# A change to a kernel

A Trainium2 kernel in raw Bass. Each change is traced through the code before it is run; then its result is given, and at the end why.

## The inputs

The reference program's inputs, by name, type and shape:

~~~text
L0_attn_hidden_states: float32 [8, 256, 256]
L0_attn_Wq: float32 [192, 256]
L0_attn_Wk: float32 [192, 256]
L0_attn_Wv: float32 [384, 256]
L0_attn_Wb: float32 [6, 256]
L0_attn_Wa: float32 [6, 256]
L0_attn_A_log: float32 [6]
L0_attn_dt_bias: float32 [6]
L0_attn_conv_wq: float32 [192, 4]
L0_attn_conv_wk: float32 [192, 4]
L0_attn_conv_wv: float32 [384, 4]
L0_attn_Wg: float32 [384, 256]
L0_attn_norm_w: float32 [64]
L0_attn_Wo: float32 [256, 384]
L0_ffn_weight: float32 [256, 256]
L0_ffn_rram_variation: float32 [256, 256]
~~~

## The kernel

This version passes the check below. Parts that the changes do not touch are left out, as marked.

~~~python
from contextlib import ExitStack
import concourse.bass as bass
from concourse import mybir
ALU = mybir.AluOpType
ACT = mybir.ActivationFunctionType
AX = mybir.AxisListType
F32 = mybir.dt.float32
I32 = mybir.dt.int32
BF16 = mybir.dt.bfloat16
P = 128
B, T, HID = 8, 256, 256
H, DK, DV, TAPS = 6, 32, 64, 4
CH = 32
NC = T // CH
PAIRS = B // 2
G3 = 3
U = G3 * NC
TOK = 2 * T
TT = TOK // P
KT = HID // P
CONV_TILES, GATE_TILES = 6, 3
VTILE_LO, VTILE_HI, VTILE_B = 3, 4, 5
HALF = CH // 2
CONV_DEPTH = 4
SLOT = [(j + CONV_DEPTH - 1) % CONV_DEPTH for j in range(CONV_TILES)]
UH = U // 2
EPS_K = 1e-6
EPS_O = 1e-5 * DK
EPS_LN = 1e-5
TH_X, TH_W, SC_W = 0.33, 0.2, 0.6
RSQRT_MAGIC = 0x5F3759DF
C_QUARTER, C_REP, C_TRI, C_STRICT, C_ONES, C_IDENT = 0, 4, 132, 260, 388, 516
# ... lines 33 to 35 left out
        self.eng, self.sem, self.n = eng, sem, 0
    def counted(self, instruction):
        self.n += 1
        instruction.then_inc(self.sem, 1)
        return self.n
    def until(self, n):
        self.eng.wait_ge(self.sem, n)
    def __call__(self, instruction):
        self.until(self.counted(instruction))
def program(nc, x, x_t, w_proj, w_conv, w_ab, a_log, dt_bias, norm_w, w_out, w_ffn, w_rram, consts, out):
    ctx = ExitStack()
    with ctx:
        def sb(name, shape, dt=F32):
            return ctx.enter_context(nc.sbuf_tensor(name, shape, dt))
        def pb(name, shape, dt=F32):
            return ctx.enter_context(nc.psum_tensor(name, shape, dt))
        def sem(name):
            return ctx.enter_context(nc.semaphore(name))
        def view(flat, start, *sizes, dt=F32):
            n = 1
            for size in sizes:
                n *= size
            words = n if dt == F32 else n // 2
            v = flat[:, start:start + words]
            if dt != F32:
                v = v.bitcast(dt)
            names = "abcde"[:len(sizes)]
            return v.rearrange(f"p ({' '.join(names)}) -> p {' '.join(names)}",
                               **dict(zip(names[1:], sizes[1:])))
        cst = sb("cst", [P, C_END])
        xt = sb("xt", [P, KT, B * T])
# ... lines 67 to 73 left out
        wsplit = sb("wsplit", [P, 3, KT, HID], BF16)
# ... lines 75 to 142 left out
        (v_o, v_n), (r_o, r_n), (t_o, t_n) = ((t[:, 0:U], t[:, U:]) for t in (v_all, r_all, t_all))
        o_ch = view(conv_buf, 0, GATE_TILES, TOK)
        hid = view(hid_buf, 0, TT, HID)
        x1 = view(x1_buf, 0, TT, HID)
        res = x1
        pos = view(tok_buf, 0, TT, HID, dt=BF16)
        xq = view(tok_buf, TT * HID // 2, TT, HID, dt=BF16)
        xq_t = view(tok_buf, TT * HID, TT, KT, P, dt=BF16)
        stats = sb("stats", [P, TT, 6])
        mv = sb("mv", [P, TT, 2])
        y_out = hid
        UF = U // 2
        end_sq = raw[:, :, :, :].rearrange("p d b t -> p (d b t)")[:, 0:U * DV].rearrange(
            "p (g c v) -> p g c v", g=G3, c=NC)
        end_hid = v_tok[:, :, :, :, :].rearrange("p g c h v -> p (g c h v)")[:, 0:TT * HID].rearrange(
            "p (b s c) -> p b s c", b=2, s=2)
        end_x1 = kq[:, :, :, :].rearrange("p g k t -> p (g k t)")[:, 0:TT * HID].rearrange(
            "p (b s c) -> p b s c", b=2, s=2)
# ... lines 161 to 163 left out
        pj = pb("pj", [P, 2, 512])
        fr = pb("fr", [P, 3, 512])
        pc = pb("pc", [P, 512])
        po = pb("po", [P, 512])
        pg = pb("pg", [P, 512])
        y_bank = (pg, pj[:, 1, :])
        turn_bank = (fr[:, 2, :], pj[:, 0, :])
        ld_const, ld_conv, ld_x0, ld_x, ld_wproj, ld_wrest, ld_small, ld_wout, ld_res, hid_moved = (
            sem(n) for n in ("ld_const", "ld_conv", "ld_x0", "ld_x", "ld_wproj", "ld_wrest", "ld_small",
                             "ld_wout", "ld_res", "hid_moved"))
        zeroed, vec_own, act_own, ffn_ready = (sem(n) for n in ("zeroed", "vec_own", "act_own", "ffn_ready"))
        proj_done, tile_out, silu_done, kc_part, on_scaled = (
            sem(n) for n in ("proj_done", "tile_out", "silu_done", "kc_part", "on_scaled"))
# ... lines 177 to 186 left out
        x32_done, p_mm, p_done, merge_mm, tt_done, rv_done = (
            sem(n) for n in ("x32_done", "p_mm", "p_done", "merge_mm", "tt_done", "rv_done"))
        ks_mm, r_done, u_mm, u_done, s_mm, s_done, sdec_done, o_mm, o_out = (
            sem(n) for n in ("ks_mm", "r_done", "u_mm", "u_done", "s_mm", "s_done", "sdec_done", "o_mm",
                             "o_out"))
        gate_mm, gate_done = (sem(n) for n in ("gate_mm", "gate_done"))
        osq_done, on_done, og_done, y_mm, y_in, xq_done, xqt_mm, xqt_done, ffn_mm, ffn_in, out_done = (
            sem(n) for n in ("osq_done", "on_done", "og_done", "y_mm", "y_in", "xq_done", "xqt_mm",
                             "xqt_done", "ffn_mm", "ffn_in", "out_done"))
        end_x, end_squared, end_gated, end_y, end_ternary = (
            sem(n) for n in ("end_x", "end_squared", "end_gated", "end_y", "end_ternary"))
        end_turned, end_moved, end_ffn, end_out, end_stored = (
            sem(n) for n in ("end_turned", "end_moved", "end_ffn", "end_out", "end_stored"))
        N_SMALL = 4
        block = ctx.enter_context(nc.Block())
        def after(eng, semaphore, count, k, per_pair):
            eng.wait_ge(semaphore, k * per_pair + count)
# ... lines 204 to 215 left out
        def first(k):
            return k == 0
        def last(k):
            return k == PAIRS - 1
        @block.sync
        def _(sp):
# ... lines 222 to 225 left out
            sp.dma_start(nw[:, :], norm_w).then_inc(ld_small, 16)
            sp.dma_start(alog[:, :], a_log.to_broadcast([P, H])).then_inc(ld_small, 16)
            sp.dma_start(dtb[:, :], dt_bias.to_broadcast([P, H])).then_inc(ld_small, 16)
            sp.dma_start(xt[:, :, TOK:], x_t.rearrange("k p n -> p k n")[:, :, TOK:]).then_inc(ld_x, 16)
            sp.dma_start(wf[:, :, :], w_ffn.rearrange("k p n -> p k n")).then_inc(hid_moved, 16)
            sp.dma_start(wr[:, :, :], w_rram.rearrange("k p n -> p k n")).then_inc(hid_moved, 16)
            sp.dma_start(wout[:, :, :], w_out.rearrange("k p n -> p k n")).then_inc(ld_wout, 16)
            x_pairs = x.rearrange("(q b) t c -> q (b t) c", b=2)
            out_pairs = out.rearrange("(q b) t c -> q (b t) c", b=2)
            def load_residual(k):
                after(sp, on_scaled, 1, k, 1)
                sp.dma_start(res[:, :, :], x_pairs[k, :, :].rearrange(
                    "(n p) c -> p n c", p=P)).then_inc(ld_res, 16)
            def store(k):
                for n in range(2):
                    after(sp, out_done, n + 1, k, 2)
                    sp.dma_start(out_pairs[k, n * T:(n + 1) * T, :].rearrange(
                        "(n p) c -> p n c", p=P), y_out[:, 2 * n:2 * n + 2, :]).then_inc(hid_moved, 16)
            load_residual(0)
            for k in range(1, PAIRS - 1):
                load_residual(k)
                store(k - 1)
            sp.wait_ge(tt_done, 2 * PAIRS)
            sp.dma_start(end_x1.rearrange("p b s c -> p (b s) c"), x_pairs[PAIRS - 1, :, :].rearrange(
                "(n p) c -> p n c", p=P)).then_inc(end_x, 16)
            out_last = out_pairs[PAIRS - 1, :, :].rearrange("(b s p) c -> p b s c", b=2, s=2)
            store(PAIRS - 2)
            for s in range(2):
                sp.wait_ge(end_out, 2 * (s + 1))
                sp.dma_start(out_last[:, :, s, :], end_hid[:, :, s, :]).then_inc(end_stored, 16)
            sp.wait_ge(hid_moved, 16 * 2 * PAIRS)
            sp.wait_ge(end_stored, 32)
        @block.tensor
        def _(pe):
# ... lines 260 to 264 left out
            def project(k, j):
                if not first(k):
                    if j < 2:
                        after(pe, dexp_done, 0, k, 1)
                    if j == 1:
                        after(pe, y_in, 0, k - 1, 2)
                if not (first(k) and j < 2):
                    after(pe, tile_out, j - 1, k, CONV_TILES)
                for t in range(KT):
# ... lines 274 to 358 left out
                    mm = by_head(po[:, g * DV:(g + 1) * DV], a_t[:, k % 2, g * NC + c, :], u_sb[:, g, :],
                                 start=(c == 0 and g == 0), stop=True, skip_group_check=True)
                mm.then_inc(o_mm, 1)
            def project_out(k, part):
                if part == 0:
                    after(pe, og_done, GATE_TILES, k, GATE_TILES)
                for n in range(2 * part, 2 * part + 2):
                    for j in range(GATE_TILES):
                        mm = pe.matmul(y_bank[part][:, (n % 2) * HID:(n % 2 + 1) * HID],
                                       o_ch[:, j, n * P:(n + 1) * P], wout[:, j, :],
                                       start=(j == 0), stop=(j == GATE_TILES - 1))
                    if n % 2:
                        mm.then_inc(y_mm, 1)
            def feed_forward(k):
                after(pe, xq_done, 1, k, 1)
                after(pe, gate_done, GATE_TILES, k, GATE_TILES)
                for n in range(TT):
                    for t in range(KT):
                        mm = pe.transpose(pg[:, :].bitcast(BF16)[:, (n * KT + t) * P:(n * KT + t + 1) * P],
                                          xq[:, n, t * P:(t + 1) * P], identb[:, :])
                mm.then_inc(xqt_mm, 1)
            def feed_forward_products(k, part):
                if part == 0:
                    after(pe, xqt_done, 1, k, 1)
                    if not last(k):
                        after(pe, tt_done, 2, k + 1, 2)
                for n in range(2 * part, 2 * part + 2):
                    for t in range(KT):
                        for w in range(3):
                            mm = pe.matmul(fr[:, n // 2, (n % 2) * HID:(n % 2 + 1) * HID], xq_t[:, n, t, :],
                                           wsplit[:, w, t, :], start=(t == 0 and w == 0),
                                           stop=(t == KT - 1 and w == 2))
                    if n % 2:
                        mm.then_inc(ffn_mm, 1)
            def end_project_out(s):
                pe.wait_ge(end_gated, GATE_TILES * (s + 1))
                for b in range(2):
                    for j in range(GATE_TILES):
                        mm = pe.matmul(y_bank[s][:, b * HID:(b + 1) * HID],
                                       o_ch[:, j, b * T + s * P:b * T + (s + 1) * P], wout[:, j, :],
                                       start=(j == 0), stop=(j == GATE_TILES - 1))
                mm.then_inc(end_y, 1)
            def end_transposes(s):
                pe.wait_ge(end_ternary, s + 1)
                for b in range(2):
                    for t in range(KT):
                        mm = pe.transpose(turn_bank[s].bitcast(BF16)[:, (b * KT + t) * P:(b * KT + t + 1) * P],
                                          end_xq[:, b, s, t * P:(t + 1) * P], identb[:, :])
                mm.then_inc(end_turned, 1)
            def end_feed_forward(s):
                pe.wait_ge(end_moved, s + 1)
                for b in range(2):
                    for t in range(KT):
                        for w in range(3):
                            mm = pe.matmul(fr[:, s, b * HID:(b + 1) * HID],
                                           end_xq_t[:, s, (b * KT + t) * P:(b * KT + t + 1) * P],
                                           wsplit[:, w, t, :], start=(t == 0 and w == 0),
                                           stop=(t == KT - 1 and w == 2))
                mm.then_inc(end_ffn, 1)
            def turn(k, front, tail):
                if front and not first(k):
                    project(k + 1, 0)
# ... lines 421 to 500 left out
            turn(PAIRS - 1, False, True)
            end_project_out(0)
            end_project_out(1)
            end_transposes(0)
            end_feed_forward(0)
            end_transposes(1)
            end_feed_forward(1)
        @block.scalar
        def _(act):
            act.dma_start(wconv[:, :, :], w_conv.rearrange("j p m -> p j m")).then_inc(ld_conv, 16)
            act.dma_start(cst[:, :], consts).then_inc(ld_const, 16)
            def tile_out_of_psum(k, j):
                after(act, proj_done, j + 1, k, CONV_TILES)
                if not first(k) or j >= CONV_DEPTH:
                    after(act, silu_done, j + 1 - CONV_DEPTH if j >= CONV_DEPTH else 0, k, CONV_TILES)
                if not first(k) and j == 1:
                    after(act, y_mm, 0, k - 1, 2)
                bank = pj[:, j % 2, :].rearrange("p (b t) -> p b t", b=2)
                act.activation(raw[:, SLOT[j], :, TAPS - 1:], bank, ACT.Copy)
                act.activation(conv[:, SLOT[j], :, :], bank, ACT.Identity,
                               scale=wconv[:, j, TAPS - 1:TAPS]).then_inc(tile_out, 1)
            def silu(k, j):
                after(act, conv_done[j], 1, k, 1)
                if not first(k) and j < 3:
                    after(act, ga_mm, 0, k, G3)
                    after(act, kq_tok_done, 0, k, 1)
                if not first(k) and j >= 3:
                    after(act, v_tok_done, 0, k, 1)
                    if k > 1:
                        after(act, ffn_in, 0, k - 1, 2)
                A, N = slice(0, 64), slice(64, P)
                both = slice(0, P)
                moves = {
                    0: [(both, None, kq[:, 0:2, 1, :])],
                    1: [(both, None, kq[:, 0:2, 0, :])],
                    2: [(A, 0, kq[A, 2, 1, :]), (A, 1, kq[N, 2, 1, :]),
                        (N, 0, kq[A, 2, 0, :]), (N, 1, kq[N, 2, 0, :])],
                    3: [(both, None, v_ch[:, 0:2, 0, :])],
                    4: [(both, None, v_ch[:, 0:2, 1, :])],
                    5: [(A, 0, v_ch[A, 2, 0, :]), (A, 1, v_ch[N, 2, 0, :]),
                        (N, 0, v_ch[A, 2, 1, :]), (N, 1, v_ch[N, 2, 1, :])],
                }[j]
                for rows, b, dst in moves:
                    src = slice(0, 2) if b is None else b
                    e = act.activation(dst, conv[rows, SLOT[j], src, :], ACT.Silu)
                e.then_inc(silu_done, 1)
# ... lines 547 to 590 left out
            def o_square(k, front):
# ... lines 592 to 595 left out
                act.activation(o_sq.rearrange("p u v -> p (u v)"),
                               o_all[:, :, :, :].rearrange("p g c v -> p (g c v)"),
                               ACT.Square).then_inc(osq_done, 1)
            def end_square(s):
                act.wait_ge(o_out, (PAIRS - 1) * NC + (s + 1) * NC // 2)
                if s == 0:
                    act.wait_ge(merge_mm, 2 * PAIRS)
                chunks = slice(s * NC // 2, (s + 1) * NC // 2)
                act.activation(end_sq[:, :, chunks, :], o_all[:, :, chunks, :], ACT.Square).then_inc(end_squared, 1)
            def end_move(s):
                act.wait_ge(end_turned, s + 1)
# ... lines 607 to 612 left out
            def turn(k, front, tail):
                handoff(k, front)
                for c in range(NC):
                    if front and c == 2:
                        silu(k + 1, 2)
                    if front and c == 4:
                        square(k + 1)
                    if front and 6 <= c < 8:
                        gate_silu(k, c - 5)
                    if not front and 3 <= c < 6:
                        gate_silu(k, c - 3)
                    u_out(k, c)
                    if tail and c == 1:
                        ternary_out(k - 1)
                    if front and c == 0:
                        silu(k + 1, 0)
                    if front and c == 1:
                        silu(k + 1, 1)
                        tile_out_of_psum(k + 1, 3)
                    if front and c == 2:
                        tile_out_of_psum(k + 1, 4)
                        silu(k + 1, 3)
                    if front and c == 3:
                        silu(k + 1, 4)
                    o_out_of_psum(k, c)
                    if front and c == 5:
                        gate_silu(k, 0)
                    if not front and c == 3:
                        end_square(0)
                    if front and c == 0:
                        tile_out_of_psum(k + 1, 1)
                        tile_out_of_psum(k + 1, 2)
                    if front and c == 2:
                        tile_out_of_psum(k + 1, 5)
                    if front and c == 3:
                        exp_d(k + 1)
                        silu(k + 1, 5)
                    if front and c == 4:
                        after(act, v_tok_done, 1, k + 1, 1)
                if front:
                    o_square(k, front)
                else:
                    end_square(1)
            act.wait_ge(ld_conv, 16)
            act.wait_ge(zeroed, 1)
            for j in range(CONV_DEPTH):
# ... lines 659 to 734 left out
            def turn(k, front):
                for c in range(NC):
                    if 1 <= c < NC - 1:
                        decay_state(k, c)
                    if front and c == 2:
                        g_masked(k + 1)
                    if front and c == 4:
                        k_decayed(k + 1)
                        d_masked(k + 1)
                        c_masked(k + 1)
                if front:
                    v_scaled(k + 1)
# ... lines 747 to 756 left out
        def _(dve):
            own = OwnResults(dve, vec_own)
            x16_final = [0, 0]
            def rsqrt_estimate(y, v, t):
                own(dve.tensor_scalar(t.bitcast(I32), v.bitcast(I32), 1, None, ALU.logical_shift_right))
                own(dve.tensor_scalar(y.bitcast(I32), t.bitcast(I32), -1, RSQRT_MAGIC, ALU.mult, ALU.add))
            def rsqrt_newton(y, v, t):
                own(dve.tensor_tensor(t, y, y, ALU.mult))
                own(dve.scalar_tensor_tensor(out=t, in0=t, scalar=-0.5, in1=v, op0=ALU.mult, op1=ALU.mult))
                own(dve.scalar_tensor_tensor(out=y, in0=t, scalar=1.5, in1=y, op0=ALU.add, op1=ALU.mult))
            def rsqrt(y, v, t):
                rsqrt_estimate(y, v, t)
                for _ in range(3):
                    rsqrt_newton(y, v, t)
            def conv_taps(k, j):
                after(dve, tile_out, j + 1, k, CONV_TILES)
                for m in range(TAPS - 1):
                    d = SLOT[j]
                    e = dve.scalar_tensor_tensor(out=conv[:, d, :, :], in0=raw[:, d, :, m:m + T],
                                                 scalar=wconv[:, j, m:m + 1], in1=conv[:, d, :, :],
                                                 op0=ALU.mult, op1=ALU.add)
                    if m < TAPS - 2:
                        own(e)
                    else:
                        e.then_inc(conv_done[j], 1)
# ... lines 782 to 885 left out
            def inverse(k, n):
                after(dve, y32_done, 1, k, 1)
                after(dve, merge_mm, n + 1, k, 2)
                if not first(k):
                    after(dve, u_mm, 0, k, NC)
                units = slice(n * UH, (n + 1) * UH)
                dve.tensor_tensor(t_t[:, units, :], y32[:, units, :],
                                  fr[:, (2, 0)[n], 0:UH * CH].rearrange("p (u t) -> p u t", u=UH),
                                  ALU.subtract).then_inc(tt_done, 1)
            def handoff(k, front, tail):
                dve.tensor_scalar(eps_o[:, :, :], ss[:, :, 1, :], EPS_O, EPS_O * EPS_K, ALU.mult, ALU.add)
                if front:
                    conv_taps(k + 1, 0)
                if tail:
                    attention_sum(k - 1, 0)
                inverse(k, 0)
                if tail:
                    attention_sum(k - 1, 1)
                inverse(k, 1)
            def residual(k, c):
                if c > 0:
# ... lines 907 to 920 left out
            def head_norm(k, tail):
# ... lines 922 to 925 left out
                                             op0=ALU.mult, op1=ALU.add))
                if tail:
                    rsqrt(r_all[:, :], v_all[:, :], t_all[:, :])
                else:
                    rsqrt(r_o, v_o, t_o)
                units = o_all[:, :, :, :].rearrange("p g c v -> p (g c) v")
                dve.tensor_tensor(units, units, r_o.unsqueeze(2).to_broadcast([P, U, DV]),
                                  ALU.mult).then_inc(on_scaled, 1)
                after(dve, on_scaled, 1, k, 1)
                if not first(k):
# ... lines 936 to 946 left out
            def gated(k):
                after(dve, on_done, 1, k, 1)
                after(dve, gate_done, GATE_TILES, k, GATE_TILES)
                for j in range(GATE_TILES):
                    dve.scalar_tensor_tensor(out=o_ch[:, j, :], in0=o_ch[:, j, :], scalar=nw[:, j:j + 1],
                                             in1=gate[:, j, :], op0=ALU.mult, op1=ALU.mult).then_inc(og_done, 1)
            def moments(src):
                for n in range(TT):
                    read = own.counted(dve.bn_stats(stats[:, n, :], src[:, n, :]))
                own.until(read)
                for n in range(TT):
                    read = own.counted(dve.bn_aggr(mv[:, n, :], stats[:, n, :]))
                own.until(read)
                own(dve.tensor_scalar(v_n, mv[:, :, 1], EPS_LN, None, ALU.add))
            def normalize(src, dst, done):
                for n in range(TT):
                    e = dve.tensor_scalar(dst[:, n, :], src[:, n, :], mv[:, n, 0:1], r_n[:, n:n + 1],
                                          ALU.subtract, ALU.mult)
                    if done is None:
                        own(e)
                    elif n % 2:
                        e.then_inc(done, 1)
            def attention_sum(k, n):
                if n == 0:
                    dve.wait_ge(ld_res, (k + 1) * 16)
                    after(dve, hid_moved, 32, k, 32)
                after(dve, y_mm, n + 1, k, 2)
                dve.tensor_tensor(hid[:, 2 * n:2 * n + 2, :].rearrange("p n c -> p (n c)"), y_bank[n][:, :],
                                  res[:, 2 * n:2 * n + 2, :].rearrange("p n c -> p (n c)"),
                                  ALU.add).then_inc(y_in, 1)
            def first_norm(k):
                after(dve, y_in, 2, k, 2)
                moments(hid)
                rsqrt(r_n, v_n, t_n)
            def ternary(k):
                normalize(hid, x1, None)
                if not last(k):
                    after(dve, kg_done, 1, k + 1, 1)
                own(dve.tensor_scalar(pos[:, :, :], x1[:, :, :], TH_X, None, ALU.is_gt))
                dve.scalar_tensor_tensor(out=xq[:, :, :], in0=x1[:, :, :], scalar=-TH_X, in1=pos[:, :, :],
                                         op0=ALU.is_lt, op1=ALU.subtract).then_inc(xq_done, 1)
            def feed_forward_sum(k):
                for n in range(2):
                    after(dve, ffn_mm, n + 1, k, 2)
                    dve.tensor_tensor(hid[:, 2 * n:2 * n + 2, :].rearrange("p n c -> p (n c)"), fr[:, n, :],
                                      x1[:, 2 * n:2 * n + 2, :].rearrange("p n c -> p (n c)"),
                                      ALU.add).then_inc(ffn_in, 1)
            head_v, head_r = ([a[:, UF:U], a[:, 0:UF]] for a in (v_all, r_all))
            def end_head_sums(s):
                chunks = slice(s * NC // 2, (s + 1) * NC // 2)
                m = m_o[:, 0:UF].rearrange("p (g c) -> p g c", g=G3)
                dve.wait_ge(end_squared, s + 1)
                own(dve.tensor_reduce(m, end_sq[:, :, chunks, :], AX.X, ALU.add))
                own(dve.scalar_tensor_tensor(out=head_v[s].rearrange("p (g c) -> p g c", g=G3), in0=m,
                                             scalar=1.0 / DV, in1=eps_o[:, :, chunks], op0=ALU.mult, op1=ALU.add))
# ... lines 1002 to 1017 left out
            def end_gate(s):
                dve.wait_ge(gate_done, GATE_TILES * PAIRS)
                for j in range(GATE_TILES):
                    o_half, g_half = (a[:, j, :].rearrange("p (b s t) -> p b s t", b=2, s=2)[:, :, s, :]
                                      for a in (o_ch, gate))
                    dve.scalar_tensor_tensor(out=o_half, in0=o_half, scalar=nw[:, j:j + 1], in1=g_half,
                                             op0=ALU.mult, op1=ALU.mult).then_inc(end_gated, 1)
            def end_factors(s):
                for b in range(2):
                    e = own.counted(dve.bn_stats(stats[:, b, :], end_hid[:, b, s, :]))
                own.until(e)
                for b in range(2):
                    e = own.counted(dve.bn_aggr(mv[:, b, :], stats[:, b, :]))
                own.until(e)
                own(dve.tensor_scalar(v_n[:, 0:2], mv[:, 0:2, 1], EPS_LN, None, ALU.add))
                rsqrt(r_n[:, 0:2], v_n[:, 0:2], t_n[:, 0:2])
            def end_first_norm(s):
                dve.wait_ge(end_x, 16)
                dve.wait_ge(end_y, s + 1)
                own(dve.tensor_tensor(end_hid[:, :, s, :], y_bank[s].rearrange("p (b c) -> p b c", b=2)
                                      if s else pg[:, :].rearrange("p (b c) -> p b c", b=2),
                                      end_x1[:, :, s, :], ALU.add))
                end_factors(s)
                for b in range(2):
                    e = own.counted(dve.tensor_scalar(end_x1[:, b, s, :], end_hid[:, b, s, :], mv[:, b, 0:1],
                                                      r_n[:, b:b + 1], ALU.subtract, ALU.mult))
                own.until(e)
                own(dve.tensor_scalar(end_pos[:, :, s, :], end_x1[:, :, s, :], TH_X, None, ALU.is_gt))
                dve.scalar_tensor_tensor(out=end_xq[:, :, s, :], in0=end_x1[:, :, s, :], scalar=-TH_X,
                                         in1=end_pos[:, :, s, :], op0=ALU.is_lt,
                                         op1=ALU.subtract).then_inc(end_ternary, 1)
            def end_second_norm(s):
                dve.wait_ge(end_ffn, s + 1)
                own(dve.tensor_tensor(end_hid[:, :, s, :], fr[:, s, :].rearrange("p (b c) -> p b c", b=2),
                                      end_x1[:, :, s, :], ALU.add))
                end_factors(s)
                for b in range(2):
                    dve.tensor_scalar(end_hid[:, b, s, :], end_hid[:, b, s, :], mv[:, b, 0:1], r_n[:, b:b + 1],
                                      ALU.subtract, ALU.mult).then_inc(end_out, 1)
            def turn(k, front, tail):
                handoff(k, front, tail)
                for c in range(NC):
                    residual(k, c)
                    if tail and c == 0:
                        first_norm(k - 1)
                    if front and c == 1:
                        conv_taps(k + 1, 2)
                    if tail and c == 2:
                        feed_forward_sum(k - 1)
                    if front and c == 2:
                        conv_taps(k + 1, 3)
                    if front and c == 3:
# ... lines 1070 to 1072 left out
                    if not front and c == 4:
                        end_head_sums(0)
                    if tail and c == 3:
                        moments(hid)
                    both = (r_all[:, UF:], v_all[:, UF:], t_all[:, UF:])
                    if not front and c == 5:
                        rsqrt_estimate(*both)
                        rsqrt_newton(*both)
                    if not front and c == 6:
                        rsqrt_newton(*both)
                        rsqrt_newton(*both)
                        end_head_scale(0)
                    if not front and c == 7:
                        end_to_channels(0)
                        end_gate(0)
                        normalize(hid, y_out, out_done)
                    if front and c == 5:
                        scaled_operands(k + 1)
                    if front and c == 6:
# ... lines 1092 to 1094 left out
                        for i in range(8, 12):
                            substitute(k + 1, i)
                    next_state(k, c)
                    if tail and c == 0:
                        ternary(k - 1)
                    if front and c == 0:
                        conv_taps(k + 1, 1)
                    if front and c == 1:
                        pair_parameters(k + 1)
                    if front and c == 2:
# ... lines 1105 to 1117 left out
                if front:
                    halves(k + 1)
                    head_norm(k, tail)
                    gated(k)
                    if tail:
                        normalize(hid, y_out, out_done)
            dve.wait_ge(ld_conv, 16)
            for j in (0, 1):
                conv_taps(0, j)
# ... lines 1127 to 1208 left out
def kernel(L0_attn_hidden_states, L0_attn_Wq, L0_attn_Wk, L0_attn_Wv, L0_attn_Wb, L0_attn_Wa, L0_attn_A_log,
# ... lines 1210 to 1241 left out
    aps = {name: nc.dram_tensor(name, a.shape, mybir.dt.from_np(a.dtype), kind="ExternalInput").ap()
           for name, a in arrays.items()}
    out = nc.dram_tensor("out", (B, T, HID), F32, kind="ExternalOutput").ap()
# ... lines 1245 to 1247 left out
~~~

## The check

Each version is built for the chip and then run in the instruction-level simulator with its race detector on. The run must end, and the outputs must be finite and agree with the reference within bounds. A version can fail by a data race, a semaphore race, a deadlock, NaN or inf, wrong values, a read of memory that it has not written, or a refusal by the build. The simulator fills memory that was never written with NaN and refuses most reads of bytes that still belong to an earlier tile.

## Change 1, to the kernel above

~~~diff
--- before.py
+++ after.py
@@ -144,12 +144,12 @@
         o_ch = view(conv_buf, 0, GATE_TILES, TOK)
         hid = view(hid_buf, 0, TT, HID)
         x1 = view(x1_buf, 0, TT, HID)
-        res = x1
         pos = view(tok_buf, 0, TT, HID, dt=BF16)
         xq = view(tok_buf, TT * HID // 2, TT, HID, dt=BF16)
         xq_t = view(tok_buf, TT * HID, TT, KT, P, dt=BF16)
         stats = sb("stats", [P, TT, 6])
         mv = sb("mv", [P, TT, 2])
+        shift = sb("shift", [P, TT])
         y_out = hid
         UF = U // 2
         end_sq = raw[:, :, :, :].rearrange("p d b t -> p (d b t)")[:, 0:U * DV].rearrange(
@@ -166,11 +166,12 @@
         pc = pb("pc", [P, 512])
         po = pb("po", [P, 512])
         pg = pb("pg", [P, 512])
-        y_bank = (pg, pj[:, 1, :])
+        y_bank = (pg, fr[:, 1, :])
+        end_bank = (pg[:, :], pj[:, 1, :])
         turn_bank = (fr[:, 2, :], pj[:, 0, :])
-        ld_const, ld_conv, ld_x0, ld_x, ld_wproj, ld_wrest, ld_small, ld_wout, ld_res, hid_moved = (
+        ld_const, ld_conv, ld_x0, ld_x, ld_wproj, ld_wrest, ld_small, ld_wout, hid_moved = (
             sem(n) for n in ("ld_const", "ld_conv", "ld_x0", "ld_x", "ld_wproj", "ld_wrest", "ld_small",
-                             "ld_wout", "ld_res", "hid_moved"))
+                             "ld_wout", "hid_moved"))
         zeroed, vec_own, act_own, ffn_ready = (sem(n) for n in ("zeroed", "vec_own", "act_own", "ffn_ready"))
         proj_done, tile_out, silu_done, kc_part, on_scaled = (
             sem(n) for n in ("proj_done", "tile_out", "silu_done", "kc_part", "on_scaled"))
@@ -190,11 +191,11 @@
             sem(n) for n in ("ks_mm", "r_done", "u_mm", "u_done", "s_mm", "s_done", "sdec_done", "o_mm",
                              "o_out"))
         gate_mm, gate_done = (sem(n) for n in ("gate_mm", "gate_done"))
-        osq_done, on_done, og_done, y_mm, y_in, xq_done, xqt_mm, xqt_done, ffn_mm, ffn_in, out_done = (
-            sem(n) for n in ("osq_done", "on_done", "og_done", "y_mm", "y_in", "xq_done", "xqt_mm",
-                             "xqt_done", "ffn_mm", "ffn_in", "out_done"))
-        end_x, end_squared, end_gated, end_y, end_ternary = (
-            sem(n) for n in ("end_x", "end_squared", "end_gated", "end_y", "end_ternary"))
+        osq_done, on_done, og_done, y_mm, norm_in, x1_done, xq_done, xqt_mm, xqt_done, ffn_mm, ffn_in, out_done = (
+            sem(n) for n in ("osq_done", "on_done", "og_done", "y_mm", "norm_in", "x1_done", "xq_done",
+                             "xqt_mm", "xqt_done", "ffn_mm", "ffn_in", "out_done"))
+        end_squared, end_gated, end_y, end_normed, end_ternary = (
+            sem(n) for n in ("end_squared", "end_gated", "end_y", "end_normed", "end_ternary"))
         end_turned, end_moved, end_ffn, end_out, end_stored = (
             sem(n) for n in ("end_turned", "end_moved", "end_ffn", "end_out", "end_stored"))
         N_SMALL = 4
@@ -230,26 +231,15 @@
             sp.dma_start(wf[:, :, :], w_ffn.rearrange("k p n -> p k n")).then_inc(hid_moved, 16)
             sp.dma_start(wr[:, :, :], w_rram.rearrange("k p n -> p k n")).then_inc(hid_moved, 16)
             sp.dma_start(wout[:, :, :], w_out.rearrange("k p n -> p k n")).then_inc(ld_wout, 16)
-            x_pairs = x.rearrange("(q b) t c -> q (b t) c", b=2)
             out_pairs = out.rearrange("(q b) t c -> q (b t) c", b=2)
-            def load_residual(k):
-                after(sp, on_scaled, 1, k, 1)
-                sp.dma_start(res[:, :, :], x_pairs[k, :, :].rearrange(
-                    "(n p) c -> p n c", p=P)).then_inc(ld_res, 16)
             def store(k):
                 for n in range(2):
                     after(sp, out_done, n + 1, k, 2)
                     sp.dma_start(out_pairs[k, n * T:(n + 1) * T, :].rearrange(
                         "(n p) c -> p n c", p=P), y_out[:, 2 * n:2 * n + 2, :]).then_inc(hid_moved, 16)
-            load_residual(0)
-            for k in range(1, PAIRS - 1):
-                load_residual(k)
-                store(k - 1)
-            sp.wait_ge(tt_done, 2 * PAIRS)
-            sp.dma_start(end_x1.rearrange("p b s c -> p (b s) c"), x_pairs[PAIRS - 1, :, :].rearrange(
-                "(n p) c -> p n c", p=P)).then_inc(end_x, 16)
             out_last = out_pairs[PAIRS - 1, :, :].rearrange("(b s p) c -> p b s c", b=2, s=2)
-            store(PAIRS - 2)
+            for k in range(PAIRS - 1):
+                store(k)
             for s in range(2):
                 sp.wait_ge(end_out, 2 * (s + 1))
                 sp.dma_start(out_last[:, :, s, :], end_hid[:, :, s, :]).then_inc(end_stored, 16)
@@ -266,8 +256,6 @@
                 if not first(k):
                     if j < 2:
                         after(pe, dexp_done, 0, k, 1)
-                    if j == 1:
-                        after(pe, y_in, 0, k - 1, 2)
                 if not (first(k) and j < 2):
                     after(pe, tile_out, j - 1, k, CONV_TILES)
                 for t in range(KT):
@@ -359,14 +347,24 @@
                     mm = by_head(po[:, g * DV:(g + 1) * DV], a_t[:, k % 2, g * NC + c, :], u_sb[:, g, :],
                                  start=(c == 0 and g == 0), stop=True, skip_group_check=True)
                 mm.then_inc(o_mm, 1)
+            ident = cst[:, C_IDENT:C_IDENT + P]
             def project_out(k, part):
+                if part == 0:
+                    after(pe, gate_done, GATE_TILES, k, GATE_TILES)
+                else:
+                    after(pe, p_done, 2, k + 1, 2)
+                for n in range(2 * part, 2 * part + 2):
+                    for t in range(KT):
+                        cols = slice((n % 2) * HID + t * P, (n % 2) * HID + (t + 1) * P)
+                        pe.matmul(y_bank[part][:, cols], xt[:, t, k * TOK + n * P:k * TOK + (n + 1) * P], ident,
+                                  start=(n % 2 == 0 and t == 0), stop=False, skip_group_check=True)
                 if part == 0:
                     after(pe, og_done, GATE_TILES, k, GATE_TILES)
                 for n in range(2 * part, 2 * part + 2):
                     for j in range(GATE_TILES):
                         mm = pe.matmul(y_bank[part][:, (n % 2) * HID:(n % 2 + 1) * HID],
                                        o_ch[:, j, n * P:(n + 1) * P], wout[:, j, :],
-                                       start=(j == 0), stop=(j == GATE_TILES - 1))
+                                       start=False, stop=(j == GATE_TILES - 1), skip_group_check=True)
                     if n % 2:
                         mm.then_inc(y_mm, 1)
             def feed_forward(k):
@@ -379,25 +377,40 @@
                 mm.then_inc(xqt_mm, 1)
             def feed_forward_products(k, part):
                 if part == 0:
+                    after(pe, x1_done, 1, k, 1)
                     after(pe, xqt_done, 1, k, 1)
                     if not last(k):
                         after(pe, tt_done, 2, k + 1, 2)
                 for n in range(2 * part, 2 * part + 2):
+                    pe.matmul(fr[:, n // 2, (n % 2) * HID:(n % 2 + 1) * HID], ident, x1[:, n, :],
+                              start=True, stop=False)
                     for t in range(KT):
                         for w in range(3):
                             mm = pe.matmul(fr[:, n // 2, (n % 2) * HID:(n % 2 + 1) * HID], xq_t[:, n, t, :],
-                                           wsplit[:, w, t, :], start=(t == 0 and w == 0),
+                                           wsplit[:, w, t, :], start=False,
                                            stop=(t == KT - 1 and w == 2))
                     if n % 2:
                         mm.then_inc(ffn_mm, 1)
             def end_project_out(s):
+                if s == 0:
+                    after(pe, gate_done, GATE_TILES, PAIRS - 1, GATE_TILES)
+                for b in range(2):
+                    rows = slice((PAIRS - 1) * TOK + b * T + s * P, (PAIRS - 1) * TOK + b * T + (s + 1) * P)
+                    for t in range(KT):
+                        pe.matmul(end_bank[s][:, b * HID + t * P:b * HID + (t + 1) * P], xt[:, t, rows], ident,
+                                  start=(b == 0 and t == 0), stop=False, skip_group_check=True)
                 pe.wait_ge(end_gated, GATE_TILES * (s + 1))
                 for b in range(2):
                     for j in range(GATE_TILES):
-                        mm = pe.matmul(y_bank[s][:, b * HID:(b + 1) * HID],
+                        mm = pe.matmul(end_bank[s][:, b * HID:(b + 1) * HID],
                                        o_ch[:, j, b * T + s * P:b * T + (s + 1) * P], wout[:, j, :],
-                                       start=(j == 0), stop=(j == GATE_TILES - 1))
+                                       start=False, stop=(j == GATE_TILES - 1), skip_group_check=True)
                 mm.then_inc(end_y, 1)
+            def end_residual(s):
+                pe.wait_ge(end_normed, 2 * (s + 1))
+                for b in range(2):
+                    pe.matmul(fr[:, s, b * HID:(b + 1) * HID], ident, end_x1[:, b, s, :],
+                              start=(b == 0), stop=False, skip_group_check=True)
             def end_transposes(s):
                 pe.wait_ge(end_ternary, s + 1)
                 for b in range(2):
@@ -412,8 +425,8 @@
                         for w in range(3):
                             mm = pe.matmul(fr[:, s, b * HID:(b + 1) * HID],
                                            end_xq_t[:, s, (b * KT + t) * P:(b * KT + t + 1) * P],
-                                           wsplit[:, w, t, :], start=(t == 0 and w == 0),
-                                           stop=(t == KT - 1 and w == 2))
+                                           wsplit[:, w, t, :], start=False,
+                                           stop=(t == KT - 1 and w == 2), skip_group_check=True)
                 mm.then_inc(end_ffn, 1)
             def turn(k, front, tail):
                 if front and not first(k):
@@ -501,8 +514,10 @@
             turn(PAIRS - 1, False, True)
             end_project_out(0)
             end_project_out(1)
+            end_residual(0)
             end_transposes(0)
             end_feed_forward(0)
+            end_residual(1)
             end_transposes(1)
             end_feed_forward(1)
         @block.scalar
@@ -596,6 +611,25 @@
                 act.activation(o_sq.rearrange("p u v -> p (u v)"),
                                o_all[:, :, :, :].rearrange("p g c v -> p (g c v)"),
                                ACT.Square).then_inc(osq_done, 1)
+            def normed(k, n, src, dst):
+                return act.activation(dst[:, n, :], src, ACT.Identity, scale=r_n[:, n:n + 1], bias=shift[:, n:n + 1])
+            def first_normed(k):
+                after(act, norm_in, 1, k, 2)
+                for n in range(TT):
+                    e = normed(k, n, y_bank[n // 2][:, (n % 2) * HID:(n % 2 + 1) * HID], x1)
+                e.then_inc(x1_done, 1)
+            def feed_forward_out(k):
+                after(act, hid_moved, 32, k, 32)
+                for n in range(2):
+                    after(act, ffn_mm, n + 1, k, 2)
+                    act.activation(hid[:, 2 * n:2 * n + 2, :].rearrange("p n c -> p (n c)"), fr[:, n, :],
+                                   ACT.Copy).then_inc(ffn_in, 1)
+            def second_normed(k):
+                after(act, norm_in, 2, k, 2)
+                for n in range(TT):
+                    e = normed(k, n, hid[:, n, :], y_out)
+                    if n % 2:
+                        e.then_inc(out_done, 1)
             def end_square(s):
                 act.wait_ge(o_out, (PAIRS - 1) * NC + (s + 1) * NC // 2)
                 if s == 0:
@@ -624,6 +658,8 @@
                     u_out(k, c)
                     if tail and c == 1:
                         ternary_out(k - 1)
+                    if not front and c == NC - 1:
+                        second_normed(k - 1)
                     if front and c == 0:
                         silu(k + 1, 0)
                     if front and c == 1:
@@ -631,6 +667,9 @@
                         tile_out_of_psum(k + 1, 3)
                     if front and c == 2:
                         tile_out_of_psum(k + 1, 4)
+                    if tail and c == 2:
+                        feed_forward_out(k - 1)
+                    if front and c == 2:
                         silu(k + 1, 3)
                     if front and c == 3:
                         silu(k + 1, 4)
@@ -642,6 +681,8 @@
                     if front and c == 0:
                         tile_out_of_psum(k + 1, 1)
                         tile_out_of_psum(k + 1, 2)
+                    if tail and c == 0:
+                        first_normed(k - 1)
                     if front and c == 2:
                         tile_out_of_psum(k + 1, 5)
                     if front and c == 3:
@@ -651,6 +692,8 @@
                         after(act, v_tok_done, 1, k + 1, 1)
                 if front:
                     o_square(k, front)
+                    if tail:
+                        second_normed(k - 1)
                 else:
                     end_square(1)
             act.wait_ge(ld_conv, 16)
@@ -896,11 +939,7 @@
                 dve.tensor_scalar(eps_o[:, :, :], ss[:, :, 1, :], EPS_O, EPS_O * EPS_K, ALU.mult, ALU.add)
                 if front:
                     conv_taps(k + 1, 0)
-                if tail:
-                    attention_sum(k - 1, 0)
                 inverse(k, 0)
-                if tail:
-                    attention_sum(k - 1, 1)
                 inverse(k, 1)
             def residual(k, c):
                 if c > 0:
@@ -926,6 +965,7 @@
                                              op0=ALU.mult, op1=ALU.add))
                 if tail:
                     rsqrt(r_all[:, :], v_all[:, :], t_all[:, :])
+                    shifts()
                 else:
                     rsqrt(r_o, v_o, t_o)
                 units = o_all[:, :, :, :].rearrange("p g c v -> p (g c) v")
@@ -952,45 +992,32 @@
                                              in1=gate[:, j, :], op0=ALU.mult, op1=ALU.mult).then_inc(og_done, 1)
             def moments(src):
                 for n in range(TT):
-                    read = own.counted(dve.bn_stats(stats[:, n, :], src[:, n, :]))
+                    read = own.counted(dve.bn_stats(stats[:, n, :], src(n)))
                 own.until(read)
                 for n in range(TT):
                     read = own.counted(dve.bn_aggr(mv[:, n, :], stats[:, n, :]))
                 own.until(read)
                 own(dve.tensor_scalar(v_n, mv[:, :, 1], EPS_LN, None, ALU.add))
-            def normalize(src, dst, done):
-                for n in range(TT):
-                    e = dve.tensor_scalar(dst[:, n, :], src[:, n, :], mv[:, n, 0:1], r_n[:, n:n + 1],
-                                          ALU.subtract, ALU.mult)
-                    if done is None:
-                        own(e)
-                    elif n % 2:
-                        e.then_inc(done, 1)
-            def attention_sum(k, n):
-                if n == 0:
-                    dve.wait_ge(ld_res, (k + 1) * 16)
-                    after(dve, hid_moved, 32, k, 32)
-                after(dve, y_mm, n + 1, k, 2)
-                dve.tensor_tensor(hid[:, 2 * n:2 * n + 2, :].rearrange("p n c -> p (n c)"), y_bank[n][:, :],
-                                  res[:, 2 * n:2 * n + 2, :].rearrange("p n c -> p (n c)"),
-                                  ALU.add).then_inc(y_in, 1)
+            def shifts():
+                dve.scalar_tensor_tensor(out=shift[:, :], in0=mv[:, :, 0], scalar=-1.0, in1=r_n,
+                                         op0=ALU.mult, op1=ALU.mult).then_inc(norm_in, 1)
             def first_norm(k):
-                after(dve, y_in, 2, k, 2)
-                moments(hid)
+                after(dve, y_mm, 2, k, 2)
+                moments(lambda n: y_bank[n // 2][:, (n % 2) * HID:(n % 2 + 1) * HID])
+                if not first(k):
+                    after(dve, out_done, 2, k - 1, 2)
                 rsqrt(r_n, v_n, t_n)
+                shifts()
+            def second_moments(k):
+                after(dve, ffn_in, 2, k, 2)
+                moments(lambda n: hid[:, n, :])
             def ternary(k):
-                normalize(hid, x1, None)
+                after(dve, x1_done, 1, k, 1)
                 if not last(k):
                     after(dve, kg_done, 1, k + 1, 1)
                 own(dve.tensor_scalar(pos[:, :, :], x1[:, :, :], TH_X, None, ALU.is_gt))
                 dve.scalar_tensor_tensor(out=xq[:, :, :], in0=x1[:, :, :], scalar=-TH_X, in1=pos[:, :, :],
                                          op0=ALU.is_lt, op1=ALU.subtract).then_inc(xq_done, 1)
-            def feed_forward_sum(k):
-                for n in range(2):
-                    after(dve, ffn_mm, n + 1, k, 2)
-                    dve.tensor_tensor(hid[:, 2 * n:2 * n + 2, :].rearrange("p n c -> p (n c)"), fr[:, n, :],
-                                      x1[:, 2 * n:2 * n + 2, :].rearrange("p n c -> p (n c)"),
-                                      ALU.add).then_inc(ffn_in, 1)
             head_v, head_r = ([a[:, UF:U], a[:, 0:UF]] for a in (v_all, r_all))
             def end_head_sums(s):
                 chunks = slice(s * NC // 2, (s + 1) * NC // 2)
@@ -1022,9 +1049,9 @@
                                       for a in (o_ch, gate))
                     dve.scalar_tensor_tensor(out=o_half, in0=o_half, scalar=nw[:, j:j + 1], in1=g_half,
                                              op0=ALU.mult, op1=ALU.mult).then_inc(end_gated, 1)
-            def end_factors(s):
+            def end_factors(bank):
                 for b in range(2):
-                    e = own.counted(dve.bn_stats(stats[:, b, :], end_hid[:, b, s, :]))
+                    e = own.counted(dve.bn_stats(stats[:, b, :], bank[:, b * HID:(b + 1) * HID]))
                 own.until(e)
                 for b in range(2):
                     e = own.counted(dve.bn_aggr(mv[:, b, :], stats[:, b, :]))
@@ -1032,28 +1059,25 @@
                 own(dve.tensor_scalar(v_n[:, 0:2], mv[:, 0:2, 1], EPS_LN, None, ALU.add))
                 rsqrt(r_n[:, 0:2], v_n[:, 0:2], t_n[:, 0:2])
             def end_first_norm(s):
-                dve.wait_ge(end_x, 16)
                 dve.wait_ge(end_y, s + 1)
-                own(dve.tensor_tensor(end_hid[:, :, s, :], y_bank[s].rearrange("p (b c) -> p b c", b=2)
-                                      if s else pg[:, :].rearrange("p (b c) -> p b c", b=2),
-                                      end_x1[:, :, s, :], ALU.add))
-                end_factors(s)
+                if s == 0:
+                    dve.wait_ge(out_done, 2 * (PAIRS - 1))
+                end_factors(end_bank[s])
                 for b in range(2):
-                    e = own.counted(dve.tensor_scalar(end_x1[:, b, s, :], end_hid[:, b, s, :], mv[:, b, 0:1],
-                                                      r_n[:, b:b + 1], ALU.subtract, ALU.mult))
-                own.until(e)
+                    e = dve.tensor_scalar(end_x1[:, b, s, :], end_bank[s][:, b * HID:(b + 1) * HID], mv[:, b, 0:1],
+                                          r_n[:, b:b + 1], ALU.subtract, ALU.mult)
+                    e.then_inc(end_normed, 1)
+                dve.wait_ge(end_normed, 2 * (s + 1))
                 own(dve.tensor_scalar(end_pos[:, :, s, :], end_x1[:, :, s, :], TH_X, None, ALU.is_gt))
                 dve.scalar_tensor_tensor(out=end_xq[:, :, s, :], in0=end_x1[:, :, s, :], scalar=-TH_X,
                                          in1=end_pos[:, :, s, :], op0=ALU.is_lt,
                                          op1=ALU.subtract).then_inc(end_ternary, 1)
             def end_second_norm(s):
                 dve.wait_ge(end_ffn, s + 1)
-                own(dve.tensor_tensor(end_hid[:, :, s, :], fr[:, s, :].rearrange("p (b c) -> p b c", b=2),
-                                      end_x1[:, :, s, :], ALU.add))
-                end_factors(s)
+                end_factors(fr[:, s, :])
                 for b in range(2):
-                    dve.tensor_scalar(end_hid[:, b, s, :], end_hid[:, b, s, :], mv[:, b, 0:1], r_n[:, b:b + 1],
-                                      ALU.subtract, ALU.mult).then_inc(end_out, 1)
+                    dve.tensor_scalar(end_hid[:, b, s, :], fr[:, s, b * HID:(b + 1) * HID], mv[:, b, 0:1],
+                                      r_n[:, b:b + 1], ALU.subtract, ALU.mult).then_inc(end_out, 1)
             def turn(k, front, tail):
                 handoff(k, front, tail)
                 for c in range(NC):
@@ -1062,8 +1086,6 @@
                         first_norm(k - 1)
                     if front and c == 1:
                         conv_taps(k + 1, 2)
-                    if tail and c == 2:
-                        feed_forward_sum(k - 1)
                     if front and c == 2:
                         conv_taps(k + 1, 3)
                     if front and c == 3:
@@ -1073,7 +1095,7 @@
                     if not front and c == 4:
                         end_head_sums(0)
                     if tail and c == 3:
-                        moments(hid)
+                        second_moments(k - 1)
                     both = (r_all[:, UF:], v_all[:, UF:], t_all[:, UF:])
                     if not front and c == 5:
                         rsqrt_estimate(*both)
@@ -1081,11 +1103,11 @@
                     if not front and c == 6:
                         rsqrt_newton(*both)
                         rsqrt_newton(*both)
+                        shifts()
                         end_head_scale(0)
                     if not front and c == 7:
                         end_to_channels(0)
                         end_gate(0)
-                        normalize(hid, y_out, out_done)
                     if front and c == 5:
                         scaled_operands(k + 1)
                     if front and c == 6:
@@ -1095,10 +1117,10 @@
                         for i in range(8, 12):
                             substitute(k + 1, i)
                     next_state(k, c)
+                    if front and c == 0:
+                        conv_taps(k + 1, 1)
                     if tail and c == 0:
                         ternary(k - 1)
-                    if front and c == 0:
-                        conv_taps(k + 1, 1)
                     if front and c == 1:
                         pair_parameters(k + 1)
                     if front and c == 2:
@@ -1119,8 +1141,6 @@
                     halves(k + 1)
                     head_norm(k, tail)
                     gated(k)
-                    if tail:
-                        normalize(hid, y_out, out_done)
             dve.wait_ge(ld_conv, 16)
             for j in (0, 1):
                 conv_taps(0, j)
~~~

### Trace

**Step 1. Hunks in order.**
- Views: `res` goes, `shift` [P, 4] fp32 is added.
- Banks: `y_bank[1]` moves from `pj[:, 1, :]` to `fr[:, 1, :]`; `end_bank` = pg, pj bank 1.
- Semaphores: `ld_res`, `y_in`, `end_x` go; `norm_in`, `x1_done`, `end_normed` arrive.
- SP: residual loads are dropped, `store(0..2)` stay.
- PE `project`: the `y_in` wait goes.
- PE `project_out`, `feed_forward_products`, `end_project_out`, `end_residual`, `end_feed_forward`: identity matmuls add the residual in PSUM.
- ACT: `first_normed`, `feed_forward_out`, `second_normed`, placed at c = 0, c = 2 and the turn's end (c = 7 in the last turn).
- DVE: `attention_sum`, `normalize`, `feed_forward_sum` go; `shifts`, `second_moments` arrive; the statistics of `first_norm` and of the end phase read PSUM; `ternary` moves behind `conv_taps(k + 1, 1)`.

**Step 2. Accumulation bits in pg and fr bank 1.** Does the single start suffice? For part 0, n = 0, t = 0 has `start=(n % 2 == 0 and t == 0)`. The Trainium skill's PSUM page says that first_mm clears the whole 2 KiB bank over the written quadrants, and that later unflagged writes overwrite clear bits. M = 128 covers every quadrant. Columns 128..511 are then overwritten by the next three transposing products, and the six `wout` matmuls add. The value is xt.T times identity, which is tokens by channels. `xt[:, t, k * TOK + n * P: ...]` for k = 2, n = 3 is columns 1408..1535, inside 2048. This closes.

**Step 3. Bits in the feed-forward.** For n = 1, `start=True` clears the bits of n = 0 in the same bank, but n = 0 has received its last of six adds and its data stay. In the end phase `end_residual(s)` starts only at b = 0 in fr bank s; transposes in between go to fr bank 2 or pj bank 0, so bank s keeps its bits until `end_feed_forward(s)` adds. The operand `ident, end_x1[:, b, s, :]` gives x1 itself.

**Step 4. Who frees pg?** `project_out(k, 0)` now writes before `og_done`. It waits `gate_done` ≥ 3(k+1), so ACT has read the gate tiles of pair k. Later, pg is read by DVE `moments` and ACT `first_normed`; the transposes of `feed_forward` wait `xq_done`, which follows DVE's `x1_done` wait. Both readers are covered.

**Step 5. Who frees fr bank 1?** Part 1 waits `p_done` 2 of k + 1. `merge` and `merge_out` are partly left out; `inverse` shows banks 2 and 0 for the merge results. The following `feed_forward_products` waits `x1_done`, which comes after `norm_in`, after the DVE reads. After the products ACT reads fr, then raises `ffn_in`; DVE waits it in `second_moments` at c = 3, ahead of the `substitute` calls it issues for k + 1. Orders that ran through the old DVE read therefore still pass through DVE.

**Step 6. Where is part 1 issued on PE?** The PE `turn` body is left out. If it came ahead of the P products of pair k + 1, a cycle would follow. The old DVE order, `attention_sum(k - 1, 1)` after `inverse(k, 0)`, allows part 1 behind the P products. No printed line shows a cycle.

**Step 7. ACT at c = 0, middle turn k = 1.** `first_normed(0)` waits `norm_in` ≥ 1, raised by DVE after `residual(1, 0)` and `y_mm` ≥ 2. ACT's `tile_out_of_psum(2, 1)` and `(2, 2)` come before it; the first waits `y_mm` ≥ 2, still guarding o_ch in conv slots 0..2. DVE's `conv_taps(2, 1)` needs only `tile_out` 14, raised before `first_normed`; then `ternary(0)` waits `x1_done`. The new chain is proj_done 15, ACT, x1_done, xq_done, PE transposes. It needs `project(2, 2)` ahead of `feed_forward(0)` on PE; that order is left out, though `ternary_out` at c = 1 fits it.

**Step 8. ACT at c = 2.** `feed_forward_out(0)` waits `hid_moved` ≥ 32 and `ffn_mm`. It stands before `silu(2, 3)`, whose wait is `ffn_in` ≥ 2, now raised by ACT itself two lines earlier. No self-block. For k = 2, `hid_moved` ≥ 96 = 32 (wf, wr) + 64 (two stores). Overwriting staged weights is ordered through `ffn_mm`, whose matmuls consume `wsplit`.

**Step 9. r_n and shift lifetimes.** Can DVE overwrite them while ACT reads? Second rsqrt: after `second_moments` waited `ffn_in`, which follows `ffn_mm` and so `x1_done`. Next pair: `first_norm(k)` waits `out_done` ≥ 2k before rsqrt. `moments` touches only stats, mv, v_n earlier, none read by ACT. End: `end_first_norm(0)` waits `out_done` ≥ 6. `norm_in` values are 1..6 in DVE order, so each wait has one meaning.

**Step 10. Second normalisation.** `o_square` precedes `second_normed(k - 1)` in front turns, and `head_norm` needs that square before `shifts`; no cycle. In the last turn DVE does `shifts` at c = 6 and ACT waits at c = 7. `second_normed` writes hid in place, after DVE's statistics read. `out_done` rises at n = 1 and 3, matching `store`. The final `hid_moved` is 32 + 96 = 128 = 16·2·4.

**Step 11. x1 buffer without the load.** ACT writes x1 for pair k in turn k + 1, after DVE's `head_norm(k)`, so the old `on_scaled` condition holds through `norm_in`. PE reads of x1 end before `ffn_mm`, which ACT waits before `ffn_in`, so ACT's later writes follow.

**Step 12. End phase.** `end_x1` lies over kq. DVE writes it after `end_y`, which PE raises after all its kq reads, since matmuls complete in order by the TensorE page of the Trainium skill. The early writes to pj bank 1 follow the `end_gated` ≥ 3 wait and every projection's read. `end_normed` ≥ 2(s+1) replaces `own` for both halves. `end_residual(0)` needs only `end_first_norm(0)`.

**Step 13. Legality and values.** bn_stats and tensor_scalar take one PSUM tensor input each; the skill's PSUM page allows that. ACT reads PSUM with [P, 1] scale and bias. `x·r − mean·r` replaces `(x − mean)·r`, a rounding-level change; flips at TH_X would be rare. `shift` adds 16 bytes.

**Step 14. Forecast.** The riskiest new access is PE's write of fr bank 1 as `y_bank[1]`, closed by `after(pe, p_done, 2, k + 1, 2)` before and `after(pe, x1_done, 1, k, 1)` behind. What remains is a possible deadlock through unseen PE order. No fault follows from the printed lines; a pass is expected.

Verdict before the run: it passes the check (chance of passing: 77 in 100).

### Result

The version passed the check. It also gave the right result on a Trainium2 chip.

## Why change 1 passed

A near version deadlocked:

~~~text
DeadlockException: Deadlock detected!
simulate(): machine quiescent with 51 timeline(s) still parked — deadlock:
  core 0 I-1522: parked on SemWait { wait: SyncWait { sync_type: semaphore, id: 166, ant_name: Some("o_out"), wait_mode: sem_ge_imm, wait_value: Some(11), wait_reg: None }, receive_overhead_ns: 29 }
  core 0 I-3873: parked on SemWait { wait: SyncWait { sync_type: semaphore, id: 179, ant_name: Some("ffn_in"), wait_mode: sem_ge_imm, wait_value: Some(2), wait_reg: None }, receive_overhead_ns: 8 }
[cut]
~~~

From that version to this one:

~~~diff
--- before.py
+++ after.py
@@ -668,4 +668,7 @@
                     if front and c == 2:
                         tile_out_of_psum(k + 1, 4)
+                    if tail and c == 2:
+                        feed_forward_out(k - 1)
+                    if front and c == 2:
                         silu(k + 1, 3)
                     if front and c == 3:
@@ -681,6 +684,4 @@
                     if tail and c == 0:
                         first_normed(k - 1)
-                    if tail and c == 2:
-                        feed_forward_out(k - 1)
                     if front and c == 2:
                         tile_out_of_psum(k + 1, 5)
~~~

The place that could most easily break is the order of two ACT calls at c = 2. `silu(k, j)` with j >= 3 holds `if k > 1: after(act, ffn_in, 0, k - 1, 2)`. In turn 1, `silu(2, 3)` therefore waits for `ffn_in` ≥ 2. In the kernel before the change `ffn_in` came from DVE (`feed_forward_sum`), so the wait was satisfied from another queue. Change 1 makes ACT itself the raiser, through `feed_forward_out(0)`, so that call must stand before `silu(2, 3)` in ACT's own program. The added `if tail and c == 2: feed_forward_out(k - 1)` does so.

The near version differs only there: its call sat after `first_normed`, behind `silu(k + 1, 3)` and `o_out_of_psum`. ACT would then wait for an increment that only its own later instruction makes. The message fits: a timeline is parked on `ffn_in` with value 2. Another is parked on `o_out` with 11 = 1·8 + 3, which `o_out_of_psum(1, 2)`, also behind the blocked `silu`, would raise. The message does not name the engines; likely I-3873 is ACT's `silu` wait, though DVE's `second_moments(0)` waits for 2 as well.

The rule comes from the code and the Trainium skill's PSUM page, which calls ScalarE's queue strict FIFO.

The trace in hindsight. Step 8 decided it: it found `ffn_in` ≥ 2 in `silu(2, 3)`, "now raised by ACT itself two lines earlier", which is exactly the order the near version breaks. The counts recompute: `hid_moved` 32 + 64 = 96 and 32 + 96 = 128, `norm_in` 1 to 6, columns 1408 to 1535.

Steps 6 and 7 left PE's issue order open because PE's `turn` is left out; the pass settles that no deadlock comes from it. Step 4 rests on `gate_silu`, step 5 on `merge`, `merge_out` and the placement of `substitute`, and step 12 on unseen kq readers; the simulator found no race there. The separate chip run gave the right result.

To carry over. When a change moves the increment of a semaphore to an engine that already waits on it, check for each trip that the incrementing call stands ahead of that wait in the engine's own program order.
